# A change to a kernel

A Trainium2 kernel in raw Bass. Each change is traced through the code before it is run; then its result is given, and at the end why.

## The inputs

The reference program's inputs, by name, type and shape:

~~~text
x: float32 [16, 128, 256]
cond_2048: float32 [16, 256]
L0_cond_coupling: float32 [256, 256]
L0_cond_bias: float32 [256]
L0_ffn_W_router: float32 [8, 256]
L0_ffn_W_sgate: float32 [1, 256]
L0_ffn_Ws_gate_up: float32 [256, 1408]
L0_ffn_Ws_down: float32 [704, 256]
L0_ffn_We_gate_up: float32 [8, 256, 352]
L0_ffn_We_down: float32 [8, 176, 256]
~~~

## The kernel

This version passes the check below.

~~~python
import math
import numpy as np
from contextlib import ExitStack
import concourse.bass as bass
from concourse import mybir
F32 = mybir.dt.float32
F16 = mybir.dt.float16
BF16 = mybir.dt.bfloat16
U32 = mybir.dt.uint32
ALU = mybir.AluOpType
ACT = mybir.ActivationFunctionType
AX = mybir.AxisListType
P = 128
B, T, N = 16, 128, 256
KC = N // P
CB = KC * B
STEPS = 8
BLOCKS = T // STEPS
TOK = STEPS * B
STAGES = 4 * STEPS
E, I_MOE, I_SH = 8, 176, 704
F = E * I_MOE + I_SH
TILES = -(-F // P)
FP = TILES * P
GROUP = 4
UPS = 3
GROUPS = -(-TILES // GROUP)
DT, EPSILON, ALPHA, BETA, CLAMP = 0.01, 0.08, 0.7, 0.8, 20.0
C = [0.5 * DT, 0.5 * DT, DT, DT / 6.0]
SHIFT = ALPHA / BETA
A1 = C[0] * EPSILON
PB = A1 * BETA
PG = A1 * C[0]
W3 = 11184811 / 2.0 ** 25
W1 = 1.0 - 2.0 * W3
P_IN_Q = [1.0 - PB, 2.0 * (1.0 - PB + PB ** 2), (1.0 - 2.0 * PB + 2.0 * PB ** 2 - 2.0 * PB ** 3) / 3.0]
P_NEXT = 1.0 - PB / 3.0 * (6.0 - 6.0 * PB + 4.0 * PB ** 2 - 2.0 * PB ** 3)
Q_NEXT = [PG / 3.0 * x for x in (1.0 - 2.0 * PB + 2.0 * PB ** 2 - 2.0 * PB ** 3, 2.0 - 2.0 * PB + 2.0 * PB ** 2,
                                 2.0 - 2.0 * PB, 1.0)]
R2_Q1 = 1.0 - PG
R3_Q1 = 1.0 + 2.0 * PB * PG
R3_Q2 = -2.0 * PG
R4_Q1 = -W3 - 2.0 * PB ** 2 * PG / 3.0
R4_Q2 = W3 + 2.0 * PB * PG / 3.0
R4_Q3 = 2.0 * W3 - 2.0 * PG / 3.0
assert np.float32(R3_Q1) == 1.0
SQUARE = [math.sqrt(c / 3.0) for c in C]
LINEAR = [C[0] + 1.0, C[1], C[2], C[3] + W1]
def err(z):
    return float(np.float32(z)) - z
R4_SUM = float(np.float32(R4_Q1)) * (1.0 + float(np.float32(R4_Q2 / R4_Q1)) + float(np.float32(R4_Q3 / R4_Q1)))
LINEAR[3] -= (R4_SUM - (R4_Q1 + R4_Q2 + R4_Q3) + R4_Q2 * err(LINEAR[0]) + R4_Q3 * (err(R2_Q1) + err(LINEAR[1]))
              + LINEAR[3] * (err(LINEAR[2]) + err(R3_Q2)))
P_LOW, P_HIGH = [C[0] * (c - SHIFT) / Q_NEXT[0] for c in (-CLAMP, CLAMP)]
P_IN_V1 = -P_IN_Q[0] * Q_NEXT[0] / R2_Q1
P_IN_Y3 = -P_IN_Q[1] * Q_NEXT[0]
P_IN_Y4 = -P_IN_Q[2] * Q_NEXT[0] / R4_Q1
UP_AT = [(3, 3), (4, 4), (6, 6), (7, 7), (9, 10), (11, 11), (12, 12), (13, 13), (15, 15), (16, 16), (18, 19),
         (20, 20), (22, 22), (23, 24), (26, 26), (27, 28), (29, 29)]
SILU_AT = [u[1] + 1 for u in UP_AT]
HIDE_AT = [5, 8, 11, 12, 13, 14, 15, 18, 19, 20, 21, 22, 25, 26, 29, 30, 31]
TURN_AT = 13
SPREAD_AT = [14, 17, 21, 25, 30]
COPY_AT = [SPREAD_AT[j // GROUP] + 1 + (j % GROUP) // 2 for j in range(TILES)]
WEIGH_AT = [16, 17, 18, 20, 21, 22, 24, 25, 26, 28, 29, 30, 34, 37, 38, 40, 41]
POOL_AT = {0, 1, 3, 10, 11, 12, *WEIGH_AT}
DOWN_AT = [17, 18, 19, 21, 23, 24, 25, 27, 28, 30, 31, 33, 37, 40, 41, 42, 46]
FINISH_AT = [STAGES + 16, STAGES + 17]
assert len(UP_AT) == len(HIDE_AT) == len(DOWN_AT) == len(WEIGH_AT) == TILES and len(SPREAD_AT) == GROUPS
assert all(h > s for h, s in zip(HIDE_AT, SILU_AT))
assert all(w >= max(s, c) and d > w for w, s, c, d in zip(WEIGH_AT, HIDE_AT, COPY_AT, DOWN_AT))
assert DOWN_AT[-1] < FINISH_AT[0] and FINISH_AT[-1] <= STAGES + DOWN_AT[0]
def units(st):
    halves = sum(u.count(st) for u in UP_AT)
    downs = DOWN_AT.count(st) + DOWN_AT.count(st + STAGES) + (st == 0)
    return 6 * halves + 8 * downs + 4 * SPREAD_AT.count(st)
WARM = [min(6, max(0, 11 - units(st))) for st in range(STAGES)]
W_PARTS = 8
W_COLS = KC * 2 * F // W_PARTS
SUM_AT = 7
MOST_AT = SUM_AT + W_PARTS
HI_AT = MOST_AT + 5
LO_AT = ([HI_AT + 1] + [s for s in range(HI_AT + 2, STAGES) for _ in range(2)]
         + [STAGES + s for s in (0, 1, 2, 3, 4, 6, 7, 9, 10, 16, 17, 23, 24)])
assert len(LO_AT) == 2 * TILES and all(s > HI_AT + i // 2 for i, s in enumerate(LO_AT))
W_STEPS = 7
HALF = STEPS // 2
X_FIRST = [15, 16]
X_AT = [1, 3]
SPLIT_FIRST = [2, 5]
SPLIT_NEXT = [17, 18, 19, 20]
SPLIT_AT = [23, 24, 27, 28]
ROUTE_OPS = 8
ROUTE_AT = {2: (1,), 3: (2,), 6: (3,), 7: (4,), 9: (6,), 10: (7,)}
ROUTE_MID = {1: (0,)}
ROUTE_LATE = {7: (5,)}
def program(nc, x, cond, coupling, bias, w_up, w_down, w_route, identity, spread, iota, e_base, out):
    ctx = ExitStack()
    with ctx:
        def sb(name, shape, dt=F32):
            return ctx.enter_context(nc.sbuf_tensor(name, shape, dt))
        def pb(name):
            return ctx.enter_context(nc.psum_tensor(name, [P, 512], F32))
        def sem(name):
            return ctx.enter_context(nc.semaphore(name))
        xs = sb("xs", [P, T, KC, B])
        cf = sb("cf", [P, KC, N])
        bias_s = sb("bias_s", [P, KC])
        wf = sb("wf", [P, KC, 2, F])
        wd = sb("wd", [P, TILES, N])
        wr = sb("wr", [P, KC, E + 1])
        ident = sb("ident", [P, P])
        ident_b = sb("ident_b", [P, P], BF16)
        sel = sb("sel", [96, FP], BF16)
        iota_s = sb("iota_s", [P, E])
        e_s = sb("e_s", [P, E])
        ones = sb("ones", [P, P])
        c16 = sb("c16", [P, 2, KC, N], F16)
        w16 = sb("w16", [P, 2, KC, 2, FP], F16)
        xb = sb("xb", [P, T, KC, B])
        x_rest = sb("x_rest", [P, T, KC, B])
        x_low = sb("x_low", [P, T, KC, B], BF16)
        ident_u = sb("ident_u", [P, P], BF16)
        bias_c = sb("bias_c", [P, KC])
        most = sb("most", [P, 2])
        w_sum = sb("w_sum", [P, W_PARTS])
        most1 = sb("most1", [1, 2])
        ebits = sb("ebits", [P, 2], U32)
        scale = sb("scale", [P, 2])
        unscale = sb("unscale", [P, 2])
        c_un = sb("c_un", [P, 4])
        q_trace = sb("q_trace", [P, KC, STEPS, B])
        q_raw = sb("q_raw", [P, KC, B])
        q_in = [None] + [sb(f"q{k}", [P, KC, B]) for k in (2, 3, 4)]
        p_first = sb("p_first", [P, KC, B])
        p_now = sb("p_now", [P, KC, B])
        p_sum = sb("p_sum", [P, KC, B])
        th_hi = sb("th_hi", [P, KC, B], F16)
        th_lo = sb("th_lo", [P, KC, B], F16)
        cubic = sb("cubic", [P, KC, B])
        force = sb("force", [P, KC, B])
        v1 = sb("v1", [P, KC, B])
        y3 = sb("y3", [P, KC, B])
        y4 = sb("y4", [P, KC, B])
        y42 = sb("y42", [P, KC, B])
        rest3 = sb("rest3", [P, KC, B])
        rest4 = sb("rest4", [P, KC, B])
        q_hi = sb("q_hi", [P, KC, TOK], F16)
        q_lo = sb("q_lo", [P, KC, TOK], F16)
        logit = sb("logit", [P, E + 1])
        top = sb("top", [P, 1])
        shifted = sb("shifted", [P, E])
        expo = sb("expo", [P, E])
        best = sb("best", [P, 8])
        which = sb("which", [P, 8], U32)
        which_f = sb("which_f", [P, 2])
        total = sb("total", [P, 1])
        share = sb("share", [P, 1])
        prob = sb("prob", [P, 2])
        first = sb("first", [P, E])
        second = sb("second", [P, E])
        gate_t = sb("gate_t", [P, 1])
        comb = sb("comb", [P, E + 1])
        comb_r = sb("comb_r", [P, E + 1])
        comb3 = sb("comb3", [P, 3, 32], BF16)
        comb_t = sb("comb_t", [96, TOK], BF16)
        comb_s = sb("comb_s", [P, TILES, TOK])
        act_s = sb("act_s", [P, 4, TOK])
        hidden = sb("hidden", [P, TILES, TOK])
        out_s = sb("out_s", [P, KC, TOK])
        coup_ps = pb("coup_ps")
        route_ps = pb("route_ps")
        up_ps = [pb(f"up_ps{i}") for i in range(UPS)]
        down_ps = pb("down_ps")
        th_ps = pb("th_ps")
        square_ps = pb("square_ps")
        th, square = [ps[:, 0:CB].rearrange("p (m b) -> p m b", m=KC) for ps in (th_ps, square_ps)]
        comb_tp = route_ps[0:96, 64:128].bitcast(BF16)
        in_cf = sem("in_cf")
        in_core = sem("in_core")
        in_const = sem("in_const")
        in_x = sem("in_x")
        in_w = sem("in_w")
        in_wd = sem("in_wd")
        setup_v = sem("setup_v")
        setup_t = sem("setup_t")
        setup_a = sem("setup_a")
        zeroed = sem("zeroed")
        x_biased = sem("x_biased")
        x_split = sem("x_split")
        ident_cast = sem("ident_cast")
        w_summed = sem("w_summed")
        w_scaled = sem("w_scaled")
        w_turned = sem("w_turned")
        w_hi_ready = sem("w_hi_ready")
        w_lo_ready = sem("w_lo_ready")
        q_ready = sem("q_ready")
        q_clipped = sem("q_clipped")
        hi_ready = sem("hi_ready")
        tanh_ready = sem("tanh_ready")
        squared = sem("squared")
        lo_ready = sem("lo_ready")
        summands = sem("summands")
        cubed = sem("cubed")
        p_summed = sem("p_summed")
        parted = sem("parted")
        q_split = sem("q_split")
        logits_ready = sem("logits_ready")
        routed = sem("routed")
        exp_ready = sem("exp_ready")
        gate_ready = sem("gate_ready")
        prob_ready = sem("prob_ready")
        turned = sem("turned")
        turned_copied = sem("turned_copied")
        spread_ready = sem("spread_ready")
        comb_copied = sem("comb_copied")
        up_ready = sem("up_ready")
        silu_ready = sem("silu_ready")
        hidden_ready = sem("hidden_ready")
        weighed = sem("weighed")
        down_ready = sem("down_ready")
        out_ready = sem("out_ready")
        stored = sem("stored")
        SETUP_V = 12
        PARTS = 7
        block = ctx.enter_context(nc.Block())
        def q0_of(i):
            return q_trace[:, :, (i - 1) % STEPS, :]
        def blocks(block_of):
            for b in range(BLOCKS):
                block_of(b)
        def ffn_stages(b, st):
            return [(f, at) for f, at in ((b - 2, st + STAGES), (b - 1, st)) if 0 <= f < BLOCKS]
        def tail_stages():
            return [x for st in range(FINISH_AT[-1] + 1) for x in ffn_stages(BLOCKS, st)]
        @block.sync
        def _(sync):
            sync.dma_start(cf[:], coupling).then_inc(in_cf, 16)
            sync.dma_start(ident[:], identity).then_inc(in_cf, 16)
            sync.dma_start(bias_s[:], bias).then_inc(in_core, 16)
            sync.dma_start(xs[:, 0:STEPS], x[:, 0:STEPS]).then_inc(in_x, 16)
            sync.dma_start(q_raw[:], cond).then_inc(in_core, 16)
            sync.dma_start(q_trace[:, :, STEPS - 1, :], cond).then_inc(in_core, 16)
            sync.dma_start(p_first[:], cond).then_inc(in_core, 16)
            sync.dma_start(wf[:], w_up).then_inc(in_w, 16)
            sync.dma_start(xs[:, STEPS:T], x[:, STEPS:T]).then_inc(in_x, 16)
            sync.dma_start(wr[:], w_route).then_inc(in_const, 16)
            sync.dma_start(iota_s[:], iota).then_inc(in_const, 16)
            sync.dma_start(e_s[:], e_base).then_inc(in_const, 16)
            sync.dma_start(sel[:], spread).then_inc(in_const, 16)
            sync.dma_start(wd[:, 0:TILES - 1, :], w_down[0:(TILES - 1) * P, :].rearrange(
                "(j p) n -> p j n", p=P)).then_inc(in_wd, 16)
            sync.dma_start(wd[0:F % P, TILES - 1, :], w_down[(TILES - 1) * P:F, :]).then_inc(in_wd, 16)
            def store(f):
                sync.wait_ge(out_ready, KC * (f + 1))
                sync.dma_start(out[:, :, bass.ts(f, TOK)], out_s[:]).then_inc(stored, 16)
            for f in range(BLOCKS):
                store(f)
            sync.wait_ge(stored, 16 * BLOCKS)
        w_flat = wf[:].rearrange("p k h f -> p (k h f)")
        hidden_flat = hidden[:].rearrange("p j t -> p (j t)")
        def upper(x, steps):
            return x[:, steps].rearrange("p t m b -> p (t m b)").bitcast(BF16)[:, 1::2]
        def flat(x, steps):
            return x[:, steps].rearrange("p t m b -> p (t m b)")
        def w_tile(j):
            cols = slice(j * P, min(F, (j + 1) * P))
            return (wf[:].rearrange("p k h f -> p (k h) f")[:, :, cols],
                    w16[:, 0].rearrange("p k h f -> p (k h) f")[:, :, cols],
                    w16[:, 1].rearrange("p k h f -> p (k h) f")[:, :, cols])
        @block.scalar
        def _(act):
            act.wait_ge(zeroed, 2)
            nc.scalar.activation(gate_t[:], gate_t[:], ACT.Silu)
            act.wait_ge(in_core, 4 * 16)
            nc.scalar.activation(bias_c[:], bias_s[:], ACT.Copy, bias=-SHIFT, scale=1.0).then_inc(setup_a, 1)
            act.wait_ge(setup_a, 1)
            def bias_x(b, m):
                act.wait_ge(in_x, 32 if b else 16)
                nc.scalar.activation(xb[:, bass.ts(b, STEPS), m, :], xs[:, bass.ts(b, STEPS), m, :],
                                     ACT.Identity, bias=bias_c[:, m:m + 1], scale=1.0).then_inc(x_biased, 1)
            for m in range(KC):
                bias_x(0, m)
            def prepare(n):
                if SUM_AT <= n < SUM_AT + W_PARTS:
                    act.wait_ge(in_w, 16)
                    part = n - SUM_AT
                    if part:
                        act.wait_ge(w_summed, part)
                    nc.scalar.activation(hidden_flat[:, 0:W_COLS], w_flat[:, bass.ts(part, W_COLS)], ACT.Abs,
                                         accum_out=w_sum[:, part:part + 1]).then_inc(w_summed, 1)
                if HI_AT <= n < HI_AT + TILES:
                    act.wait_ge(w_scaled, W_STEPS)
                    w, w_hi, _ = w_tile(n - HI_AT)
                    nc.scalar.mul(w_hi, w, scale[:, 1:2]).then_inc(w_hi_ready, 1)
                b, st = n // STAGES, n % STAGES
                for m, at in enumerate(X_AT if b else X_FIRST):
                    if st == at and b + 1 < BLOCKS:
                        bias_x(b + 1, m)
            def tanh(b, st):
                if st % 4:
                    q = q_in[st % 4]
                else:
                    q = q_raw
                if isinstance(b, int) and b == 0 and st == 0:
                    act.wait_ge(in_core, 4 * 16)
                else:
                    act.wait_ge(q_ready, b * STAGES + st)
                nc.scalar.activation(th_hi[:], q[:], ACT.Tanh).then_inc(hi_ready, 1)
                nc.scalar.activation(th, q[:], ACT.Tanh).then_inc(tanh_ready, 1)
                if st % 4 == 0:
                    t = (b * STAGES + st) // 4
                    if t:
                        act.wait_ge(q_clipped, t)
                    q = q0_of(st // 4)
                else:
                    q = q[:]
                nc.scalar.activation(square, q, ACT.Square, scale=SQUARE[st % 4]).then_inc(squared, 1)
            def ffn(f, st):
                if st == 0:
                    act.wait_ge(q_clipped, (f + 1) * STEPS)
                    if not (isinstance(f, int) and f == 0):
                        act.wait_ge(up_ready, f * TILES)
                    nc.scalar.copy(q_hi[:], q_trace[:].rearrange("p m t b -> p m (t b)")).then_inc(q_split, 1)
                if st == 2:
                    act.wait_ge(routed, f * ROUTE_OPS + 1)
                    nc.scalar.activation(gate_t[:], logit[:, E:E + 1], ACT.Tanh, scale=0.5).then_inc(gate_ready, 1)
                if st == 7:
                    act.wait_ge(routed, f * ROUTE_OPS + 5)
                    nc.scalar.mul(prob[:], best[:, 0:2], share[:, 0:1]).then_inc(prob_ready, 1)
                if st in (11, 12):
                    act.wait_ge(parted, f * PARTS + (3, 5)[st - 11])
                    if st == 11:
                        nc.scalar.copy(comb3[:, 0, 0:E + 1], comb[:]).then_inc(parted, 1)
                    else:
                        nc.scalar.copy(comb3[:, 1, 0:E + 1], comb_r[:]).then_inc(parted, 1)
                if st == TURN_AT + 1:
                    act.wait_ge(turned, f + 1)
                    nc.scalar.copy(comb_t[:], comb_tp).then_inc(turned_copied, 1)
                for j in range(TILES):
                    if SILU_AT[j] == st:
                        act.wait_ge(up_ready, f * TILES + j + 1)
                        if not (isinstance(f, int) and f * TILES + j < 4):
                            act.wait_ge(hidden_ready, f * TILES + j - 3)
                        nc.scalar.activation(act_s[:, j % 4, :], up_ps[(f * TILES + j) % UPS][:, 0:TOK], ACT.Silu,
                                             scale=unscale[:, 1:2]).then_inc(silu_ready, 1)
                    if COPY_AT[j] == st:
                        act.wait_ge(spread_ready, f * GROUPS + j // GROUP + 1)
                        if not (isinstance(f, int) and f == 0):
                            act.wait_ge(weighed, f * TILES + j - TILES + 1)
                        nc.scalar.copy(comb_s[:, j, :], route_ps[:, (j % GROUP) * TOK:(j % GROUP + 1) * TOK]
                                       ).then_inc(comb_copied, 1)
            def one_block(b):
                for st in range(STAGES):
                    tanh(b, st)
                    prepare(b * STAGES + st)
                    for f, at in ffn_stages(b, st):
                        ffn(f, at)
            blocks(one_block)
            for f, at in tail_stages():
                ffn(f, at)
        @block.tensor
        def _(pe):
            def turn(col):
                return nc.tensor.matmul(route_ps[0:1, 0:P], most[:, col:col + 1], ident[:], start=True, stop=True)
            def widen(col):
                return nc.tensor.matmul(route_ps[:, 0:1], ones[0:1, :], most1[0:1, col:col + 1], start=True,
                                        stop=True)
            pe.wait_ge(in_cf, 2 * 16)
            pe.wait_ge(setup_v, 1)
            turn(0).then_inc(setup_t, 1)
            pe.wait_ge(setup_v, 2)
            widen(0).then_inc(setup_t, 1)
            def prepare(n):
                if n == MOST_AT:
                    pe.wait_ge(w_scaled, 1)
                    turn(1).then_inc(w_turned, 1)
                if n == MOST_AT + 1:
                    pe.wait_ge(w_scaled, 2)
                    widen(1).then_inc(w_turned, 1)
            def couple(b, st):
                n = b * STAGES + st
                if n == 0:
                    pe.wait_ge(setup_v, 10)
                else:
                    pe.wait_ge(q_ready, n)
                if st % (4 * HALF) == 0:
                    pe.wait_ge(x_split, 4 * b + 2 + 2 * (st // (4 * HALF)))
                t = b * STEPS + st // 4
                at = slice(t, t + 1)
                for x, piece in enumerate((upper(xb, at), upper(x_rest, at), flat(x_low, at))):
                    nc.tensor.matmul(coup_ps[:, 0:CB], ident_u[:], piece, start=x == 0, stop=False,
                                     skip_group_check=True)
                if n > STAGES:
                    for _ in range(WARM[st - 1]):
                        nc.tensor.matmul(coup_ps[:, 2 * P:3 * P], c16[:, 0, 0, 0:P], c16[:, 0, 0, 0:P],
                                         start=False, stop=True, skip_group_check=True)
                pe.wait_ge(hi_ready, n + 1)
                for part in range(2):
                    for m in range(KC):
                        for k in range(KC):
                            nc.tensor.matmul(coup_ps[:, m * B:(m + 1) * B], c16[:, part, k, m * P:(m + 1) * P],
                                             th_hi[:, k, :], start=False, stop=False, skip_group_check=True)
                pe.wait_ge(lo_ready, b * STAGES + st + 1)
                for m in range(KC):
                    for k in range(KC):
                        last = nc.tensor.matmul(coup_ps[:, m * B:(m + 1) * B], c16[:, 0, k, m * P:(m + 1) * P],
                                                th_lo[:, k, :], start=False, stop=True, skip_group_check=True)
                last.then_inc(summands, 1)
            def ffn(f, st):
                first_block = isinstance(f, int) and f == 0
                if st == 0:
                    pe.wait_ge(q_clipped, (f + 1) * STEPS)
                    if not first_block:
                        pe.wait_ge(comb_copied, f * TILES)
                    for k in range(KC):
                        last = nc.tensor.matmul(route_ps[:, 0:E + 1], q_trace[:, k, :, :], wr[:, k, :],
                                                start=k == 0, stop=k == KC - 1)
                    last.then_inc(logits_ready, 1)
                if st == TURN_AT:
                    pe.wait_ge(parted, (f + 1) * PARTS)
                    if first_block:
                        pe.wait_ge(ident_cast, 1)
                    nc.tensor.transpose(comb_tp, comb3[:].rearrange("p a b -> p (a b)"), ident_b[:]
                                        ).then_inc(turned, 1)
                for g in range(GROUPS):
                    if SPREAD_AT[g] == st:
                        if g == 0:
                            pe.wait_ge(turned_copied, f + 1)
                        else:
                            pe.wait_ge(comb_copied, f * TILES + g * GROUP)
                        tiles = range(g * GROUP, min(TILES, (g + 1) * GROUP))
                        for j in tiles:
                            last = nc.tensor.matmul(route_ps[:, (j % GROUP) * TOK:(j % GROUP + 1) * TOK],
                                                    sel[:, j * P:(j + 1) * P], comb_t[:], start=True, stop=True)
                        last.then_inc(spread_ready, 1)
                for j in range(TILES):
                    for h in range(2):
                        if UP_AT[j][h] == st:
                            if j == h == 0:
                                pe.wait_ge(q_split, (KC + 1) * (f + 1))
                            if h == 0:
                                if first_block:
                                    pe.wait_ge(w_hi_ready, j + 1)
                                    pe.wait_ge(w_lo_ready, 2 * (j + 1))
                                if not (first_block and j < UPS):
                                    pe.wait_ge(hidden_ready, f * TILES + j - UPS + 1)
                            n = 0
                            for k in range(KC):
                                for part, q in ((0, q_hi), (0, q_lo), (1, q_hi)):
                                    last = nc.tensor.matmul(
                                        up_ps[(f * TILES + j) % UPS][:, h * TOK:(h + 1) * TOK],
                                        w16[:, part, k, h, j * P:(j + 1) * P], q[:, k, :],
                                        start=n == 0, stop=n == 3 * KC - 1)
                                    n += 1
                            if h:
                                last.then_inc(up_ready, 1)
                for j in range(TILES):
                    if DOWN_AT[j] == st:
                        pe.wait_ge(weighed, f * TILES + j + 1)
                        if j == 0 and not first_block:
                            pe.wait_ge(out_ready, KC * f)
                        for m in range(KC):
                            last = nc.tensor.matmul(down_ps[:, m * TOK:(m + 1) * TOK],
                                                    wd[:, j, m * P:(m + 1) * P], hidden[:, j, :],
                                                    start=j == m == 0, stop=j == TILES - 1,
                                                    skip_group_check=True)
                        last.then_inc(down_ready, 1)
            def one_block(b):
                for st in range(STAGES):
                    couple(b, st)
                    prepare(b * STAGES + st)
                    if b == 1 and st == 0:
                        pe.wait_ge(in_wd, 2 * 16)
                        pe.wait_ge(in_const, 4 * 16)
                    for f, at in ffn_stages(b, st)[::-1]:
                        ffn(f, at)
            blocks(one_block)
            for f, at in tail_stages():
                ffn(f, at)
        @block.vector
        def _(dve):
            done = [0]
            def step(ins):
                done[0] += 1
                ins.then_inc(setup_v, 1)
                dve.wait_ge(setup_v, done[0])
            nc.vector.memset(w_sum[:], 0.0).then_inc(zeroed, 1)
            nc.vector.memset(gate_t[:], 0.0).then_inc(zeroed, 1)
            nc.vector.memset(ones[:], 1.0)
            nc.vector.memset(comb3[:], 0.0)
            nc.vector.memset(w16[:, :, :, :, F:FP], 0.0)
            nc.vector.memset(wd[(F % P):P, TILES - 1, :], 0.0)
            dve.wait_ge(in_cf, 2 * 16)
            step(nc.vector.tensor_reduce(most[:, 0:1], cf[:], AX.XY, ALU.max, apply_absolute_value=True))
            dve.wait_ge(setup_t, 1)
            step(nc.vector.reduce_max(most1[0:1, 0:1], route_ps[0:1, 0:P], AX.X))
            def power(x, col):
                e = ebits[:, col:col + 1]
                if x == 0:
                    return nc.vector.tensor_copy(most[:, col:col + 1], route_ps[:, 0:1])
                if x == 1:
                    return nc.vector.tensor_scalar(e, most[:, col:col + 1].bitcast(U32), 0x7F800000, None,
                                                   ALU.bitwise_and)
                if x == 2:
                    return nc.vector.tensor_scalar(e, e, float(61 << 23), None, ALU.max)
                if x == 3:
                    return nc.vector.tensor_scalar(scale[:, col:col + 1].bitcast(U32), e, -1.0, float(268 << 23),
                                                   ALU.mult, ALU.add)
                return nc.vector.tensor_scalar(unscale[:, col:col + 1].bitcast(U32), e, float(-(14 << 23)), None,
                                               ALU.add)
            dve.wait_ge(setup_t, 2)
            for x in range(5):
                step(power(x, 0))
            step(nc.vector.tensor_scalar(c16[:, 0], cf[:], scale[:, 0:1], None, ALU.mult))
            step(nc.vector.scalar_tensor_tensor(c16[:, 1], cf[:], scale[:, 0:1], c16[:, 0], ALU.mult,
                                                ALU.subtract))
            step(nc.vector.tensor_scalar(ident_u[:], ident[:], scale[:, 0:1], None, ALU.mult))
            for k in (0, 2, 3):
                last = nc.vector.tensor_scalar(c_un[:, k:k + 1], unscale[:, 0:1], C[k], None, ALU.mult)
            step(last)
            dve.wait_ge(in_core, 4 * 16)
            step(nc.vector.tensor_scalar(p_now[:], p_first[:], SHIFT, C[0] / Q_NEXT[0], ALU.subtract, ALU.mult))
            assert done[0] == SETUP_V
            def split_x(b, part):
                first = b * STEPS + part // 2 * HALF
                steps = slice(first, first + HALF)
                if part % 2 == 0:
                    dve.wait_ge(x_biased, KC * (b + 1))
                    op = nc.vector.scalar_tensor_tensor(flat(x_rest, steps), flat(xb, steps), 1.0,
                                                        upper(xb, steps), ALU.mult, ALU.subtract)
                else:
                    dve.wait_ge(x_split, 4 * b + part)
                    op = nc.vector.scalar_tensor_tensor(flat(x_low, steps), flat(x_rest, steps), 1.0,
                                                        upper(x_rest, steps), ALU.mult, ALU.subtract)
                op.then_inc(x_split, 1)
            split_x(0, 0)
            split_x(0, 1)
            def prepare(n):
                if n == 2:
                    nc.vector.tensor_copy(ident_b[:], ident[:]).then_inc(ident_cast, 1)
                if n == MOST_AT:
                    dve.wait_ge(w_summed, W_PARTS)
                    nc.vector.reduce_sum(most[:, 1:2], w_sum[:], AX.X).then_inc(w_scaled, 1)
                if n == MOST_AT + 1:
                    dve.wait_ge(w_turned, 1)
                    nc.vector.reduce_max(most1[0:1, 1:2], route_ps[0:1, 0:P], AX.X).then_inc(w_scaled, 1)
                if n == MOST_AT + 2:
                    dve.wait_ge(w_turned, 2)
                if MOST_AT + 2 <= n < MOST_AT + 5:
                    for x in ((0, 1), (2, 3), (4,))[n - MOST_AT - 2]:
                        if x:
                            dve.wait_ge(w_scaled, x + 2)
                        power(x, 1).then_inc(w_scaled, 1)
                b, st = n // STAGES, n % STAGES
                if b == 0 and st in SPLIT_FIRST:
                    split_x(0, 2 + SPLIT_FIRST.index(st))
                at = SPLIT_AT if b else SPLIT_NEXT
                if b + 1 < BLOCKS and st in at:
                    split_x(b + 1, at.index(st))
                for i, at in enumerate(LO_AT):
                    if at == n:
                        w, w_hi, w_lo = [x[:, KC * (i % 2):KC * (i % 2 + 1)] for x in w_tile(i // 2)]
                        if i % 2 == 0:
                            dve.wait_ge(w_hi_ready, i // 2 + 1)
                        nc.vector.scalar_tensor_tensor(w_lo, w, scale[:, 1:2], w_hi, ALU.mult, ALU.subtract
                                                       ).then_inc(w_lo_ready, 1)
            def scan_stage(b, st, slot, mid, late):
                i, k = st // 4, st % 4
                n = b * STAGES + st
                t = b * STEPS + i
                q = q_in[k][:] if k else q0_of(i)
                def add(out, q, factor, to):
                    return nc.vector.scalar_tensor_tensor(out, q, factor, to, ALU.mult, ALU.add)
                def add_to_p():
                    add(p_sum[:], q, Q_NEXT[k] / Q_NEXT[0], p_sum[:]).then_inc(p_summed, 1)
                if k == 0 and t:
                    dve.wait_ge(q_ready, n)
                    if i == 1 and b:
                        dve.wait_ge(q_split, (KC + 1) * b)
                    nc.vector.tensor_scalar(q, q_raw[:], CLAMP, -CLAMP, ALU.min, ALU.max).then_inc(q_clipped, 1)
                prepare(n)
                slot()
                if k:
                    dve.wait_ge(q_ready, n)
                if k == 1:
                    add(y3[:], p_now[:], P_IN_Y3, q0_of(i))
                    add_to_p()
                elif k == 2:
                    add_to_p()
                    add(rest3[:], q_in[1][:], R3_Q2, y3[:])
                elif k == 3:
                    add_to_p()
                    add(rest4[:], q_in[2][:], R4_Q3 / R4_Q1, y42[:])
                mid()
                dve.wait_ge(tanh_ready, n + 1)
                nc.vector.tensor_tensor(th_lo[:], th, th_hi[:], ALU.subtract).then_inc(lo_ready, 1)
                dve.wait_ge(squared, n + 1)
                nc.vector.scalar_tensor_tensor(cubic[:], square, LINEAR[k], q, ALU.subtract, ALU.mult
                                               ).then_inc(cubed, 1)
                if k == 0:
                    add(p_sum[:], p_now[:], P_NEXT, q)
                elif k == 1:
                    add(y4[:], p_now[:], P_IN_Y4, q0_of(i))
                elif k == 2:
                    add(y42[:], q_in[1][:], R4_Q2 / R4_Q1, y4[:])
                else:
                    dve.wait_ge(p_summed, t * 3 + 3)
                    nc.vector.tensor_scalar(p_now[:], p_sum[:], P_HIGH, P_LOW, ALU.min, ALU.max)
                dve.wait_ge(cubed, n + 1)
                rest, factor = ((p_now, -Q_NEXT[0]), (v1, R2_Q1), (rest3, 1.0), (rest4, R4_Q1))[k]
                nc.vector.scalar_tensor_tensor(force[:], rest[:], factor, cubic[:], ALU.mult, ALU.subtract
                                               ).then_inc(summands, 1)
                late()
                if k == 0:
                    add(v1[:], p_now[:], P_IN_V1, q)
                dve.wait_ge(summands, 2 * (n + 1))
                nc.vector.scalar_tensor_tensor(
                    q_raw[:] if k == 3 else q_in[k + 1][:], coup_ps[:, 0:CB].rearrange("p (m b) -> p m b", m=KC),
                    c_un[:, (0, 0, 2, 3)[k]:(0, 0, 2, 3)[k] + 1], force[:], ALU.mult, ALU.add
                ).then_inc(q_ready, 1)
            def route(f, r):
                if r:
                    dve.wait_ge(routed, f * ROUTE_OPS + r)
                if r == 0:
                    dve.wait_ge(logits_ready, f + 1)
                    op = nc.vector.tensor_copy(logit[:], route_ps[:, 0:E + 1])
                elif r == 1:
                    op = nc.vector.reduce_max(top[:], logit[:, 0:E], AX.X)
                elif r == 2:
                    op = nc.vector.tensor_scalar(shifted[:], logit[:, 0:E], top[:, 0:1], None, ALU.subtract)
                elif r == 3:
                    dve.wait_ge(exp_ready, f + 1)
                    nc.vector.reduce_sum(total[:], expo[:], AX.X)
                    op = nc.vector.max(best[:], expo[:])
                elif r == 4:
                    nc.vector.reciprocal(share[:], total[:])
                    op = nc.vector.max_index(which[:], best[:], expo[:])
                elif r == 5:
                    op = nc.vector.tensor_copy(which_f[:], which[:, 0:2])
                else:
                    rank, one_hot = r - 6, (first, second)[r - 6]
                    if rank == 0:
                        dve.wait_ge(prob_ready, f + 1)
                        if f == 0:
                            dve.wait_ge(in_const, 4 * 16)
                    op = nc.vector.tensor_scalar(one_hot[:], iota_s[:], which_f[:, rank:rank + 1],
                                                 prob[:, rank:rank + 1], ALU.is_equal, ALU.mult)
                op.then_inc(routed, 1)
            def finish_chunk(f, m):
                dve.wait_ge(down_ready, TILES * (f + 1))
                if f:
                    dve.wait_ge(stored, 16 * f)
                nc.vector.tensor_tensor(
                    out_s[:, m, :].rearrange("p (t b) -> p t b", t=STEPS),
                    down_ps[:, m * TOK:(m + 1) * TOK].rearrange("p (t b) -> p t b", t=STEPS),
                    xs[:, bass.ts(f, STEPS), m, :], ALU.add).then_inc(out_ready, 1)
            def ffn(f, st):
                for r in ROUTE_AT.get(st, ()):
                    route(f, r)
                for j in range(TILES):
                    if HIDE_AT[j] == st:
                        dve.wait_ge(silu_ready, f * TILES + j + 1)
                        if f:
                            dve.wait_ge(down_ready, f * TILES + j - TILES + 1)
                        nc.vector.tensor_tensor(hidden[:, j, :], act_s[:, j % 4, :],
                                                up_ps[(f * TILES + j) % UPS][:, TOK:2 * TOK], ALU.mult
                                                ).then_inc(hidden_ready, 1)
                if st in FINISH_AT:
                    finish_chunk(f, FINISH_AT.index(st))
            def ffn_mid(f, st):
                for r in ROUTE_MID.get(st, ()):
                    route(f, r)
            def ffn_late(f, st):
                for r in ROUTE_LATE.get(st, ()):
                    route(f, r)
            def one_block(b):
                for st in range(STAGES):
                    def slot(st=st):
                        for f, at in ffn_stages(b, st):
                            ffn(f, at)
                    def mid(st=st):
                        for f, at in ffn_stages(b, st):
                            ffn_mid(f, at)
                    def late(st=st):
                        for f, at in ffn_stages(b, st):
                            ffn_late(f, at)
                    scan_stage(b, st, slot, mid, late)
            blocks(one_block)
            dve.wait_ge(q_ready, BLOCKS * STAGES)
            nc.vector.tensor_scalar(q_trace[:, :, STEPS - 1, :], q_raw[:], CLAMP, -CLAMP, ALU.min, ALU.max
                                    ).then_inc(q_clipped, 1)
            for f, at in tail_stages():
                ffn(f, at)
                ffn_mid(f, at)
                ffn_late(f, at)
        @block.gpsimd
        def _(pool):
            pool.wait_ge(setup_v, SETUP_V)
            def ffn(f, st):
                if st < KC:
                    pool.wait_ge(q_split, (KC + 1) * f + 1)
                    nc.gpsimd.tensor_tensor(q_lo[:, st], q_trace[:, st].rearrange("p t b -> p (t b)"), q_hi[:, st],
                                            ALU.subtract).then_inc(q_split, 1)
                if st == 3:
                    pool.wait_ge(routed, f * ROUTE_OPS + 3)
                    if f == 0:
                        pool.wait_ge(in_const, 4 * 16)
                    nc.gpsimd.tensor_tensor(expo[:], e_s[:], shifted[:], ALU.pow).then_inc(exp_ready, 1)
                if st == 10:
                    pool.wait_ge(routed, (f + 1) * ROUTE_OPS)
                    pool.wait_ge(gate_ready, f + 1)
                    nc.gpsimd.tensor_tensor(comb[:, 0:E], first[:], second[:], ALU.add).then_inc(parted, 1)
                    nc.gpsimd.tensor_scalar(comb[:, E:E + 1], gate_t[:], 0.5, 0.5, ALU.mult, ALU.add
                                            ).then_inc(parted, 1)
                    pool.wait_ge(parted, f * PARTS + 2)
                    nc.gpsimd.tensor_scalar(comb[:], comb[:], unscale[:, 1:2], None, ALU.mult).then_inc(parted, 1)
                if st == 11:
                    pool.wait_ge(parted, f * PARTS + 4)
                    nc.gpsimd.tensor_tensor(comb_r[:], comb[:], comb3[:, 0, 0:E + 1], ALU.subtract
                                            ).then_inc(parted, 1)
                if st == 12:
                    pool.wait_ge(parted, f * PARTS + 6)
                    nc.gpsimd.tensor_tensor(comb3[:, 2, 0:E + 1], comb_r[:], comb3[:, 1, 0:E + 1],
                                            ALU.subtract).then_inc(parted, 1)
                for j in range(TILES):
                    if WEIGH_AT[j] == st:
                        pool.wait_ge(hidden_ready, f * TILES + j + 1)
                        pool.wait_ge(comb_copied, f * TILES + j + 1)
                        nc.gpsimd.tensor_tensor(hidden[:, j, :], hidden[:, j, :], comb_s[:, j, :], ALU.mult
                                                ).then_inc(weighed, 1)
            def one_block(b):
                for st in range(STAGES):
                    for f, at in ffn_stages(b, st):
                        if at in POOL_AT:
                            pool.wait_ge(summands, 2 * (b * STAGES + st + 1))
                            ffn(f, at)
            blocks(one_block)
            for f, at in tail_stages():
                ffn(f, at)
def kernel(x, cond_2048, L0_cond_coupling, L0_cond_bias, L0_ffn_W_router, L0_ffn_W_sgate,
           L0_ffn_Ws_gate_up, L0_ffn_Ws_down, L0_ffn_We_gate_up, L0_ffn_We_down):
    import ml_dtypes
    import numpy as np
    import concourse.bacc as bacc
    from concourse.bass_utils import run_bass_kernel_spmd
    def features_first(w):
        w = np.asarray(w)
        return np.ascontiguousarray(w.reshape(KC, P, *w.shape[1:]).swapaxes(0, 1))
    up = np.asarray(L0_ffn_We_gate_up)
    shared = np.asarray(L0_ffn_Ws_gate_up)
    halves = [np.concatenate([up[:, :, h * I_MOE:(h + 1) * I_MOE].transpose(1, 0, 2).reshape(N, E * I_MOE),
                              shared[:, h * I_SH:(h + 1) * I_SH]], axis=1) for h in range(2)]
    down = np.concatenate([np.asarray(L0_ffn_We_down).reshape(E * I_MOE, N), np.asarray(L0_ffn_Ws_down)])
    spread = np.zeros((96, FP), ml_dtypes.bfloat16)
    for part in range(3):
        for e in range(E):
            spread[32 * part + e, e * I_MOE:(e + 1) * I_MOE] = 1
        spread[32 * part + E, E * I_MOE:F] = 1
    arrays = {
        "x": np.ascontiguousarray(np.asarray(x).reshape(B, T, KC, P).transpose(3, 1, 2, 0)),
        "cond": features_first(np.asarray(cond_2048).T),
        "coupling": features_first(np.asarray(L0_cond_coupling).T),
        "bias": features_first(L0_cond_bias),
        "w_up": features_first(np.stack(halves, axis=1)),
        "w_down": down,
        "w_route": features_first(np.concatenate([np.asarray(L0_ffn_W_router), np.asarray(L0_ffn_W_sgate)]).T),
        "identity": np.eye(P, dtype=np.float32),
        "spread": spread,
        "iota": np.tile(np.arange(E, dtype=np.float32), (P, 1)),
        "e_base": np.full((P, E), np.e, np.float32),
    }
    nc = bacc.Bacc("TRN2", target_bir_lowering=False, num_devices=1)
    args = {n: nc.dram_tensor(f"in_{n}", a.shape, mybir.dt.from_np(a.dtype), kind="ExternalInput").ap()
            for n, a in arrays.items()}
    out = nc.dram_tensor("out_0", (P, KC, T * B), F32, kind="ExternalOutput").ap()
    program(nc, **args, out=out)
    r = run_bass_kernel_spmd(nc, [{f"in_{n}": a for n, a in arrays.items()}], core_ids=[0])
    got = r.results[0]["out_0"]
    return np.ascontiguousarray(got.reshape(P, KC, T, B).transpose(3, 2, 1, 0).reshape(B, T, N))
~~~

## The check

Each version is built for the chip and then run in the instruction-level simulator with its race detector on. The run must end, and the outputs must be finite and agree with the reference within bounds. A version can fail by a data race, a semaphore race, a deadlock, NaN or inf, wrong values, a read of memory that it has not written, or a refusal by the build. The simulator fills memory that was never written with NaN and refuses most reads of bytes that still belong to an earlier tile.

## Change 1, to the kernel above

~~~diff
--- before.py
+++ after.py
@@ -44,7 +44,8 @@
 R4_Q2 = W3 + 2.0 * PB * PG / 3.0
 R4_Q3 = 2.0 * W3 - 2.0 * PG / 3.0
 assert np.float32(R3_Q1) == 1.0
-SQUARE = [math.sqrt(c / 3.0) for c in C]
+SQUARE = math.sqrt(C[0] / 3.0)
+THIRD = [c / 3.0 for c in C]
 LINEAR = [C[0] + 1.0, C[1], C[2], C[3] + W1]
 def err(z):
     return float(np.float32(z)) - z
@@ -137,6 +138,7 @@
         p_sum = sb("p_sum", [P, KC, B])
         th_hi = sb("th_hi", [P, KC, B], F16)
         th_lo = sb("th_lo", [P, KC, B], F16)
+        square = sb("square", [P, KC, B])
         cubic = sb("cubic", [P, KC, B])
         force = sb("force", [P, KC, B])
         v1 = sb("v1", [P, KC, B])
@@ -174,7 +176,7 @@
         down_ps = pb("down_ps")
         th_ps = pb("th_ps")
         square_ps = pb("square_ps")
-        th, square = [ps[:, 0:CB].rearrange("p (m b) -> p m b", m=KC) for ps in (th_ps, square_ps)]
+        th, square_first = [ps[:, 0:CB].rearrange("p (m b) -> p m b", m=KC) for ps in (th_ps, square_ps)]
         comb_tp = route_ps[0:96, 64:128].bitcast(BF16)
         in_cf = sem("in_cf")
         in_core = sem("in_core")
@@ -203,6 +205,7 @@
         summands = sem("summands")
         cubed = sem("cubed")
         p_summed = sem("p_summed")
+        y4_ready = sem("y4_ready")
         parted = sem("parted")
         q_split = sem("q_split")
         logits_ready = sem("logits_ready")
@@ -312,10 +315,7 @@
                     t = (b * STAGES + st) // 4
                     if t:
                         act.wait_ge(q_clipped, t)
-                    q = q0_of(st // 4)
-                else:
-                    q = q[:]
-                nc.scalar.activation(square, q, ACT.Square, scale=SQUARE[st % 4]).then_inc(squared, 1)
+                    nc.scalar.activation(square_first, q0_of(st // 4), ACT.Square, scale=SQUARE).then_inc(squared, 1)
             def ffn(f, st):
                 if st == 0:
                     act.wait_ge(q_clipped, (f + 1) * STEPS)
@@ -579,41 +579,48 @@
                     if i == 1 and b:
                         dve.wait_ge(q_split, (KC + 1) * b)
                     nc.vector.tensor_scalar(q, q_raw[:], CLAMP, -CLAMP, ALU.min, ALU.max).then_inc(q_clipped, 1)
-                prepare(n)
-                slot()
+                if k == 0:
+                    prepare(n)
+                    slot()
+                elif k == 1:
+                    add(y3[:], p_now[:], P_IN_Y3, q0_of(i))
+                elif k == 2:
+                    add(rest3[:], q_in[1][:], R3_Q2, y3[:])
+                else:
+                    dve.wait_ge(y4_ready, t + 1)
+                    add(rest4[:], q_in[2][:], R4_Q3 / R4_Q1, y42[:])
                 if k:
                     dve.wait_ge(q_ready, n)
-                if k == 1:
-                    add(y3[:], p_now[:], P_IN_Y3, q0_of(i))
+                    nc.vector.scalar_tensor_tensor(square[:], q, THIRD[k], q, ALU.mult, ALU.mult).then_inc(squared, 1)
                     add_to_p()
-                elif k == 2:
-                    add_to_p()
-                    add(rest3[:], q_in[1][:], R3_Q2, y3[:])
-                elif k == 3:
-                    add_to_p()
-                    add(rest4[:], q_in[2][:], R4_Q3 / R4_Q1, y42[:])
+                    dve.wait_ge(squared, n + 1)
+                    nc.vector.scalar_tensor_tensor(cubic[:], square[:], LINEAR[k], q, ALU.subtract, ALU.mult
+                                                   ).then_inc(cubed, 1)
                 mid()
                 dve.wait_ge(tanh_ready, n + 1)
                 nc.vector.tensor_tensor(th_lo[:], th, th_hi[:], ALU.subtract).then_inc(lo_ready, 1)
-                dve.wait_ge(squared, n + 1)
-                nc.vector.scalar_tensor_tensor(cubic[:], square, LINEAR[k], q, ALU.subtract, ALU.mult
-                                               ).then_inc(cubed, 1)
                 if k == 0:
+                    dve.wait_ge(squared, n + 1)
+                    nc.vector.scalar_tensor_tensor(cubic[:], square_first, LINEAR[k], q, ALU.subtract, ALU.mult
+                                                   ).then_inc(cubed, 1)
                     add(p_sum[:], p_now[:], P_NEXT, q)
-                elif k == 1:
-                    add(y4[:], p_now[:], P_IN_Y4, q0_of(i))
-                elif k == 2:
-                    add(y42[:], q_in[1][:], R4_Q2 / R4_Q1, y4[:])
-                else:
-                    dve.wait_ge(p_summed, t * 3 + 3)
-                    nc.vector.tensor_scalar(p_now[:], p_sum[:], P_HIGH, P_LOW, ALU.min, ALU.max)
                 dve.wait_ge(cubed, n + 1)
                 rest, factor = ((p_now, -Q_NEXT[0]), (v1, R2_Q1), (rest3, 1.0), (rest4, R4_Q1))[k]
                 nc.vector.scalar_tensor_tensor(force[:], rest[:], factor, cubic[:], ALU.mult, ALU.subtract
                                                ).then_inc(summands, 1)
-                late()
                 if k == 0:
                     add(v1[:], p_now[:], P_IN_V1, q)
+                elif k == 1:
+                    add(y4[:], p_now[:], P_IN_Y4, q0_of(i))
+                elif k == 2:
+                    add(y42[:], q_in[1][:], R4_Q2 / R4_Q1, y4[:]).then_inc(y4_ready, 1)
+                else:
+                    dve.wait_ge(p_summed, t * 3 + 3)
+                    nc.vector.tensor_scalar(p_now[:], p_sum[:], P_HIGH, P_LOW, ALU.min, ALU.max)
+                if k:
+                    prepare(n)
+                    slot()
+                late()
                 dve.wait_ge(summands, 2 * (n + 1))
                 nc.vector.scalar_tensor_tensor(
                     q_raw[:] if k == 3 else q_in[k + 1][:], coup_ps[:, 0:CB].rearrange("p (m b) -> p m b", m=KC),
~~~

### Trace

1. The hunks, in order.
 - Constants: `SQUARE` becomes one scalar for stage kind 0; `THIRD` holds c/3 for each kind.
 - Buffers: new SBUF `square` [P, KC, B], 128 bytes per partition.
 - PSUM view: the view of bank `square_ps` is renamed `square_first`.
 - Semaphores: new `y4_ready`.
 - Scalar queue: the Square activation runs only when `st % 4 == 0`.
 - Vector queue, `scan_stage`: for k≠0 the square is made on VectorE and `cubic` moves before `mid()`; `y3`, `rest3`, `rest4` move ahead of the `q_ready` wait; `y4`, `y42`, `p_now` move after `force`; for k≠0 `prepare` and `slot` also move after `force`.

2. Values. The old square was (q·sqrt(c/3))². The new one is `scalar_tensor_tensor(square[:], q, THIRD[k], q, ALU.mult, ALU.mult)`, that is q·(c/3)·q. `cubic` remains (square − LINEAR[k])·q. For k=0, `SQUARE` is sqrt(C[0]/3), the former entry 0. No other line reads `SQUARE`. Only rounding differs.

3. Operand legality. `square`, `q_in[k]` and `cubic` are fp32 SBUF operands starting at partition 0, so the quadrant hang in the Trainium skill's VectorE page does not arise. The k=0 cubic has one PSUM input, `square_first`, beside SBUF `q`. `square[:]` is written in each k≠0 stage before its read, behind `dve.wait_ge(squared, n + 1)`. Legal.

4. Does `squared`, now incremented by two engines, let a wait be met by the wrong increment?
 - t=0: ScalarE makes it 1 and VectorE waits for 1. k=1 makes 2 and waits 2; k=2 makes 3, k=3 makes 4, each waited for.
 - The fifth increment, ScalarE's, needs `q_ready` ≥ 4 and `q_clipped` ≥ 1. The clip is issued only after VectorE has passed the wait for `squared` ≥ 4.
 - Middle, t=50: ScalarE's increment takes 200 to 201, VectorE waits 201, then adds 202, 203, 204. Last, t=127: 509, then 510, 511, 512.
 Each increment follows a wait on the preceding one, so the count is exact.

5. Are same-engine reads on VectorE covered? The VectorE page says that DRAIN does not make a same-engine read after write safe, so each moved read needs a wait. The queue is strict FIFO, and waits on a later instruction's completion stand after each producer below.
 - k=1, `y3` reads `p_now` and `q0_of(i)`. `p_now` came from the previous k=3, with the k=0 `q_ready` wait after it. The clip came before the k=0 `squared` and `cubed` waits. At t=0, `p_now` is covered by its setup `step` and q0 by `in_core`.
 - k=2, `rest3` reads `q_in[1]` and `y3`. `q_in[1]` was waited for through `q_ready` at k=1; `y3` precedes the `squared` and `cubed` waits of k=1.
 - k=3, `rest4` reads `q_in[2]`, waited for at k=2, and `y42`. Since `y42` is issued after `force` of k=2, the earlier waits do not cover it; `.then_inc(y4_ready, 1)` and `dve.wait_ge(y4_ready, t + 1)` do: 1 at t=0, 51 at t=50, 128 at t=127.
 - `y42` reads `y4`, issued late in k=1; the k=2 `q_ready` wait lies between.
 - `force` reads `rest3` or `rest4`, issued before `square`, and `cubic`; `squared` and `cubed` cover them. `v1` is issued late in k=0, followed by the k=1 `q_ready` wait.

6. The p chain: `p_sum` is written at k=0, then updated once per k≠0 after that stage's `q_ready` wait. `p_now` waits `p_summed` ≥ 3t+3, still before its read of `p_sum`. Its next readers come after the following k=0 `q_ready` wait. `y4` reads `p_now` at k=1, before the write at k=3.

7. Did the removed ScalarE Square carry an ordering that is now lost? VectorE overwrites `q_in[k]` a step later, and the remaining ScalarE readers are the two tanh, whose completion is in `tanh_ready`. For k=0 the clipped q read is covered by VectorE's `squared` wait. ScalarE's next write of `square_ps` waits `q_clipped`, whose clip follows the `cubed` wait after VectorE's read of that bank. `th` is rewritten only after `q_ready`, and VectorE's read of it precedes `summands`. Nothing is lost.

8. With `slot` later, `lo_ready` and the VectorE `summands` increment no longer imply that this stage's slot has run. Which consumers leaned on that?
 - Pool waits `summands`, but weighing also waits `hidden_ready` and `comb_copied`, `expo` waits `routed` ≥ 8f+3, and `comb` waits 8(f+1).
 - TensorE `up` waits `hidden_ready`; `down` waits `weighed` and `out_ready`; `widen(1)` waits `w_scaled` 2; weights wait `w_hi_ready` and `w_lo_ready`; couple waits `x_split`.
 - ScalarE waits `routed`, `hidden_ready`, `weighed`, `w_scaled`.
 Every slot product has its own semaphore, so the lost implication is not needed.

9. Does the later slot make a cycle?
 - Stage 11: TensorE finishes couple, then up tile 5 waits for hidden tile 2, which VectorE makes in its slot at `HIDE_AT[2]` = 11. That slot waits for silu 2, from stage 7. The q update then needs only the finished couple.
 - Stage 7: ScalarE waits `routed` 8f+5, made by route 4 in that slot, which waits only for route 3. Route 5 in `late()` still follows it.
 - Stage 3: Pool waits `summands` of that stage, from `force` before the slot, then route 2. Route 3 at stage 6 waits for Pool.
 - Stage 17: TensorE down 0 waits `out_ready` KC·f; the second finish chunk in that slot waits for old down tiles, finished at stage 14, and for earlier stores.
 - HIDE tiles are each at least one stage after their SILU, and reuse waits for down tiles of the block before, the last at stage 46−32 = 14 against HIDE 31.
 No cycle appears.

10. `prepare` in its later place: n=15 waits for `w_summed` 8, completed by ScalarE at n=14. The power steps run at n=17, 18, 19, each behind `w_scaled` x+2; ScalarE starts the hi weights at n=20. `LO_AT` begins at 21 after hi tile 0. The last lo entry is n=56 and up tile 16 begins at n=61. `split_x` parts end by stage 28 of the block before use; for block 0 at stages 2 and 5, before stage 16.

11. `mid` now precedes `slot` for k≠0. Its only entry is route 0 at stage 1, while `ROUTE_AT` starts at 2, so the chain stays in order. Route 0 still waits `logits_ready` before the stage-4 clip reuses `q_trace`. In banks, slot reads of `up_ps` and `down_ps` remain guarded by `up_ready` through silu, `hidden_ready`, `down_ready` and `out_ready`, as the PSUM page requires between engines. The `WARM` writes in `coup_ps` wait `q_ready` and precede that stage's `summands` increment.

12. Weighing: no fault was found. The riskiest new access is `rest4` reading `y42`, closed by `dve.wait_ge(y4_ready, t + 1)`; next is the shared `squared`, ordered by its waits and by `q_clipped`. The forecast is a pass, with residual risk in the many cross-engine orders around the moved slot.

Verdict before the run: it passes the check (chance of passing: 90 in 100).

### Result

The version passed the check.

## Why change 1 passed

A near version failed with a data race:

~~~text
RaceCondition: Single-core race (core 0)
READ(y42) without proper synchronization with prior op WRITE(y42) which is DVE instruction #43, but this READ is only synchronized with DVE instructions through #42.
Prior Instruction I-18347 : DVE TensorScalarPtr out=[dt.float32@y42_set:[[32, 128], [1, 32]]] in=[dt.float32@q2_set:[[32, 128], [1, 32]], -1.0000000012795902, dt.float32@y4_set:[[32, 128], [1, 32]]] op0=AluOpType.mult reverse0=False op1=AluOpType.add reverse1=False apply_transpose=False is_tensor_scalar_addr=False is_scalar_tensor_tensor=True is_tensor_tensor_scan=False negate_second_output=False 
[cut]
~~~

From that version to this one:

~~~diff
--- before.py
+++ after.py
@@ -206,4 +206,5 @@
         cubed = sem("cubed")
         p_summed = sem("p_summed")
+        y4_ready = sem("y4_ready")
         parted = sem("parted")
         q_split = sem("q_split")
@@ -587,4 +588,5 @@
                     add(rest3[:], q_in[1][:], R3_Q2, y3[:])
                 else:
+                    dve.wait_ge(y4_ready, t + 1)
                     add(rest4[:], q_in[2][:], R4_Q3 / R4_Q1, y42[:])
                 if k:
@@ -612,5 +614,5 @@
                     add(y4[:], p_now[:], P_IN_Y4, q0_of(i))
                 elif k == 2:
-                    add(y42[:], q_in[1][:], R4_Q2 / R4_Q1, y4[:])
+                    add(y42[:], q_in[1][:], R4_Q2 / R4_Q1, y4[:]).then_inc(y4_ready, 1)
                 else:
                     dve.wait_ge(p_summed, t * 3 + 3)
~~~

The change issues `rest4` before the k=3 `dve.wait_ge(q_ready, n)` and issues `y42` after `force` at k=2. The wait following `y42`, `dve.wait_ge(summands, 2 * (n + 1))`, counts `force`, issued ahead of `y42`, so it does not cover `y42`. In the starting kernel `rest4` stood after the k=3 `q_ready` wait. That wait needs the k=2 update, a later VectorE instruction than `y42`.

The near version lacks only the `y4_ready` semaphore, with its `.then_inc(y4_ready, 1)` and `dve.wait_ge(y4_ready, t + 1)`. Its message reports a READ(y42) against DVE instruction #43, synchronized only through #42. I-18347 is the `y42` write, with `q2` and `y4` as inputs. The reader is likely `rest4`, the only reader of `y42` in the code, and #42 is likely `force`; the printed part of the message names neither.

The added pair closes this: one increment per t, waited for as t + 1, so 1 at t=0 and 128 at t=127.

The deciding rule, that a same-engine read on VectorE needs synchronization reaching its producer, comes from the message. The Trainium skill's VectorE page agrees: DRAIN does not make a same-engine read after write safe. Other moved reads, of `y3`, `y4`, `v1` and `p_now`, have a `q_ready` or `squared`/`cubed` wait in between.

The trace in hindsight. The forecast was right. Step 5 decided it: it saw that `y42` comes after `force`, that earlier waits miss it, and that `y4_ready` covers it; the near version's message confirms that hazard. Step 10 has one false claim: "The power steps run at n=17, 18, 19, each behind `w_scaled` x+2". There are five steps, and the wait sits under `if x:`; x=0 is instead behind `dve.wait_ge(w_turned, 2)`, and x=1 to 4 wait for `w_scaled` 3 to 6. The order still holds. The run settles, in the simulator, the doubts over the shared `squared` count and over a cycle from the later `slot`; it says nothing of a chip.

To carry over. When instructions on one VectorE queue are moved past waits, check for each moved read that some wait between it and its producer counts that producer or a later compute instruction of the queue, directly or through another engine's wait, or that an explicit drain stands between; a wait that reaches only the instruction before the producer, with nothing else between, leaves a race.
